# Placement of the joint value-weight products c2 and c4 within the first pair's output phase

A Trainium2 kernel in Tile, reviewed for correctness before it was run.

## The reference

~~~python
import numpy as np
import jax
import jax.numpy as jnp
def _softmax(x, axis=-1):
    return jax.nn.softmax(x, axis=axis)
def _gelu(x):
    return jax.nn.gelu(x, approximate=True)
def _silu(x):
    return jax.nn.silu(x)
def _sigmoid(x):
    return jax.nn.sigmoid(x)
def _layernorm(x, axis=-1, eps=1e-05):
    m = jnp.mean(x, axis=axis, keepdims=True)
    v = jnp.var(x, axis=axis, keepdims=True)
    return (x - m) / jnp.sqrt(v + eps)
def _scatter_add(tgt, idx, src, axis=0):
    return tgt.at[idx].add(src)
def _segment_sum(src, seg, n):
    return jax.ops.segment_sum(src, seg, n)
kernel_name = 'mk_pixart_seq_d1_seqx_r4_8f379d'
def setup_inputs(seed: int=0):
    np.random.seed(seed)
    _w = jnp.asarray
    def _rec_inputs():
        import jax
        import jax.numpy as jnp
        _rk = jax.random.key(seed)
        x = -0.0003929 + 0.9999 * jax.random.normal(jax.random.fold_in(_rk, 1), (8, 512, 256), jnp.float32)
        _lenS = 512 - jax.random.randint(jax.random.fold_in(_rk, 7), (8,), 0, max(1, 512 // 4) + 1, jnp.int32)
        _lenS2 = 64 - jax.random.randint(jax.random.fold_in(_rk, 8), (8,), 0, max(1, 64 // 4) + 1, jnp.int32)
        cond_1024 = 0.00782532 + 1.00527 * jax.random.normal(jax.random.fold_in(_rk, 11), (8, 256), jnp.float32)
        _ctx_1024P = jax.random.normal(jax.random.fold_in(_rk, 12), (8, 16, 256), jnp.float32)
        _ctx_1024c = jax.random.dirichlet(jax.random.fold_in(_rk, 512), 0.3 * jnp.ones((16,), jnp.float32), (8, 64))
        _ctx_1024t = jnp.einsum('bsk,bkd->bsd', _ctx_1024c, _ctx_1024P)
        _ctx_1024t = _ctx_1024t * jax.lax.rsqrt(jnp.mean(jnp.square(_ctx_1024t)) + 1e-12) * 0.953939
        ctx_1024 = -0.000761806 + 0.999296 * (_ctx_1024t + 0.3 * jax.random.normal(jax.random.fold_in(_rk, 612), (8, 64, 256), jnp.float32))
        return (x, cond_1024, ctx_1024)
    x, cond_1024, ctx_1024 = _rec_inputs()
    def _L0_xcond_setup():
        import jax, jax.numpy as jnp
        import numpy as np
        H = 256
        RH = 2 * H
        E = 3
        B, T, P = (8, 512, 64)
        LN_EPS = 1e-05
        def _layer_norm(x, gamma, beta):
            mu = jnp.mean(x, axis=-1, keepdims=True)
            var = jnp.mean(jnp.square(x - mu), axis=-1, keepdims=True)
            return (x - mu) * jax.lax.rsqrt(var + LN_EPS) * gamma + beta
        key = jax.random.key(seed)
        ks = jax.random.split(key, 24)
        s = lambda fan_in: 1.0 / np.sqrt(fan_in)
        inp = {'mix_hidden_states': jax.random.normal(ks[0], (B, T, H), jnp.float32), 'global_anchor': jax.random.normal(ks[1], (B, H), jnp.float32), 'prototype_bank': jax.random.normal(ks[2], (B, P, H), jnp.float32), 'ln_gamma': jnp.ones((H,), jnp.float32), 'ln_beta': jnp.zeros((H,), jnp.float32), 'Wq': jax.random.normal(ks[3], (H, H), jnp.float32) * s(H), 'Wk': jax.random.normal(ks[4], (H, H), jnp.float32) * s(H), 'Wv': jax.random.normal(ks[5], (H, H), jnp.float32) * s(H), 'router_W': jax.random.normal(ks[6], (3 * H, E), jnp.float32) * s(3 * H), 'router_b': jnp.zeros((E,), jnp.float32), 'e_w1': jax.random.normal(ks[7], (E, 3 * H, RH), jnp.float32) * s(3 * H), 'e_b1': jnp.zeros((E, RH), jnp.float32), 'e_w2': jax.random.normal(ks[8], (E, RH, H), jnp.float32) * s(RH), 'e_b2': jnp.zeros((E, H), jnp.float32), 'gate_w1': jax.random.normal(ks[9], (3 * H, H), jnp.float32) * s(3 * H), 'gate_b1': jnp.zeros((H,), jnp.float32), 'gate_w2': jax.random.normal(ks[10], (H, H), jnp.float32) * s(H), 'gate_b2': jnp.zeros((H,), jnp.float32), 'out_w': jax.random.normal(ks[11], (H, H), jnp.float32) * s(H), 'out_b': jnp.zeros((H,), jnp.float32)}
        return inp
    _L0_xcond_all = _L0_xcond_setup()
    _L0_xcond_in = {k: v for k, v in _L0_xcond_all.items() if k in ('ln_gamma', 'ln_beta', 'Wq', 'Wk', 'Wv', 'router_W', 'router_b', 'e_w1', 'e_b1', 'e_w2', 'e_b2', 'gate_w1', 'gate_b1', 'gate_w2', 'gate_b2', 'out_w', 'out_b')}
    del _L0_xcond_all
    return {'x': x, 'cond_1024': cond_1024, 'ctx_1024': ctx_1024, 'L0_xcond_ln_gamma': _L0_xcond_in['ln_gamma'], 'L0_xcond_ln_beta': _L0_xcond_in['ln_beta'], 'L0_xcond_Wq': _L0_xcond_in['Wq'], 'L0_xcond_Wk': _L0_xcond_in['Wk'], 'L0_xcond_Wv': _L0_xcond_in['Wv'], 'L0_xcond_router_W': _L0_xcond_in['router_W'], 'L0_xcond_router_b': _L0_xcond_in['router_b'], 'L0_xcond_e_w1': _L0_xcond_in['e_w1'], 'L0_xcond_e_b1': _L0_xcond_in['e_b1'], 'L0_xcond_e_w2': _L0_xcond_in['e_w2'], 'L0_xcond_e_b2': _L0_xcond_in['e_b2'], 'L0_xcond_gate_w1': _L0_xcond_in['gate_w1'], 'L0_xcond_gate_b1': _L0_xcond_in['gate_b1'], 'L0_xcond_gate_w2': _L0_xcond_in['gate_w2'], 'L0_xcond_gate_b2': _L0_xcond_in['gate_b2'], 'L0_xcond_out_w': _L0_xcond_in['out_w'], 'L0_xcond_out_b': _L0_xcond_in['out_b']}
def reference(x, cond_1024, ctx_1024, L0_xcond_ln_gamma, L0_xcond_ln_beta, L0_xcond_Wq, L0_xcond_Wk, L0_xcond_Wv, L0_xcond_router_W, L0_xcond_router_b, L0_xcond_e_w1, L0_xcond_e_b1, L0_xcond_e_w2, L0_xcond_e_b2, L0_xcond_gate_w1, L0_xcond_gate_b1, L0_xcond_gate_w2, L0_xcond_gate_b2, L0_xcond_out_w, L0_xcond_out_b):
    import jax
    import jax.numpy as jnp
    def _L0_xcond_ref(mix_hidden_states, global_anchor, prototype_bank, ln_gamma, ln_beta, Wq, Wk, Wv, router_W, router_b, e_w1, e_b1, e_w2, e_b2, gate_w1, gate_b1, gate_w2, gate_b2, out_w, out_b):
        import jax, jax.numpy as jnp
        import numpy as np
        H = 256
        RH = 2 * H
        E = 3
        B, T, P = (8, 512, 64)
        LN_EPS = 1e-05
        def _layer_norm(x, gamma, beta):
            mu = jnp.mean(x, axis=-1, keepdims=True)
            var = jnp.mean(jnp.square(x - mu), axis=-1, keepdims=True)
            return (x - mu) * jax.lax.rsqrt(var + LN_EPS) * gamma + beta
        x = mix_hidden_states
        nx = _layer_norm(x, ln_gamma, ln_beta)
        q = nx @ Wq
        k = prototype_bank @ Wk
        v = prototype_bank @ Wv
        scores = jnp.einsum('bth,bph->btp', q, k) * H ** (-0.5)
        weights = jax.nn.softmax(scores, axis=-1)
        evidence = jnp.einsum('btp,bph->bth', weights, v)
        anchor = jnp.broadcast_to(global_anchor[:, None, :], nx.shape)
        combined = jnp.concatenate([nx, evidence, anchor], axis=-1)
        router_logits = combined @ router_W + router_b
        router_probs = jax.nn.softmax(router_logits, axis=-1)
        h = jax.nn.silu(jnp.einsum('btc,ecr->bter', combined, e_w1) + e_b1)
        expert_out = jnp.einsum('bter,erh->bteh', h, e_w2) + e_b2
        routed = jnp.sum(expert_out * router_probs[..., None], axis=-2)
        g = jax.nn.sigmoid(jax.nn.silu(combined @ gate_w1 + gate_b1) @ gate_w2 + gate_b2)
        refined_delta = g * (routed @ out_w + out_b)
        return x + refined_delta
    x = _L0_xcond_ref(x, cond_1024, ctx_1024, L0_xcond_ln_gamma, L0_xcond_ln_beta, L0_xcond_Wq, L0_xcond_Wk, L0_xcond_Wv, L0_xcond_router_W, L0_xcond_router_b, L0_xcond_e_w1, L0_xcond_e_b1, L0_xcond_e_w2, L0_xcond_e_b2, L0_xcond_gate_w1, L0_xcond_gate_b1, L0_xcond_gate_w2, L0_xcond_gate_b2, L0_xcond_out_w, L0_xcond_out_b)
    return x
_drawn_inputs = setup_inputs
def setup_inputs(seed=0):
    import zlib
    import numpy as np
    out = dict(_drawn_inputs(seed))
    spreads = {'L0_xcond_ln_gamma': (1.0, 0.2),
     'L0_xcond_ln_beta': (0.0, 0.622),
     'L0_xcond_router_b': (0.0, 0.8),
     'L0_xcond_e_b1': (0.0, 0.41),
     'L0_xcond_e_b2': (0.0, 0.1),
     'L0_xcond_gate_b1': (0.0, 0.8),
     'L0_xcond_gate_b2': (0.0, 0.8),
     'L0_xcond_out_b': (0.0, 0.1)}
    factors = {}
    for name, (base, spread) in spreads.items():
        noise = np.random.default_rng([zlib.crc32(name.encode()), seed]).standard_normal(out[name].shape)
        drawn = base * np.exp(spread * noise) if base else spread * noise
        out[name] = jnp.asarray(drawn.astype(out[name].dtype))
    for name, factor in factors.items():
        out[name] = (out[name] * factor).astype(out[name].dtype)
    return out
~~~

## The kernel before

This version passed the check below.

Parts that the change does not touch are left out, as marked.

~~~python
from contextlib import ExitStack
import concourse.bass as bass
import concourse.tile as tile
from concourse import mybir
from concourse.masks import make_identity
from concourse._compat import with_exitstack
F32 = mybir.dt.float32
AF = mybir.ActivationFunctionType
ALU = mybir.AluOpType
AX = mybir.AxisListType
PSUM = bass.MemoryType.PSUM
@with_exitstack
def kernel_body(
    ctx: ExitStack,
    tc: tile.TileContext,
    x: bass.AP,
    cond: bass.AP,
    context: bass.AP,
    ln_gamma: bass.AP,
    ln_beta: bass.AP,
    Wq: bass.AP,
    Wk: bass.AP,
# ... lines 23 to 36 left out
):
    nc = tc.nc
    P = 128
    B, T, H = x.shape
    CT = context.shape[1]
    E, C3, RH = e_w1.shape
    KH = H // P
    NT = T // P
    RC = RH // P
    NE = E * RC
    NCH = NE + H // P
    G0 = E * RH
    R0 = G0 + H
    ED = E - 1
    NP = B // 2
    LN_EPS = 1e-5
    SCALE = float(H) ** -0.5
    const = ctx.enter_context(tc.tile_pool(name="const", bufs=1))
    dram = ctx.enter_context(tc.tile_pool(name="dram", bufs=2, space=bass.MemoryType.DRAM))
    setup = ctx.enter_context(tc.tile_pool(name="setup", bufs=2))
    xpool = ctx.enter_context(tc.tile_pool(name="xpool", bufs=2))
    npool = ctx.enter_context(tc.tile_pool(name="npool", bufs=2))
    work = ctx.enter_context(tc.tile_pool(name="work", bufs=2))
    hpool = ctx.enter_context(tc.tile_pool(name="hpool", bufs=1))
    psum = ctx.enter_context(tc.tile_pool(name="psum", bufs=1, space=PSUM))
    spare = []
    bank_of = {}
    def bank(i, name):
        ps = psum.tile([P, 512], F32, tag=f"b{i}", name=name)
# ... lines 66 to 73 left out
    def h_tile(i, g, name):
        return hpool.tile([P, RC, T], F32, tag=f"h{i}{g}", name=name)
    ident = const.tile([P, P], F32, tag="ident", name="ident")
    make_identity(nc, ident)
    eps_t = const.tile([P, 1], F32, tag="eps_t", name="eps_t")
    warm_t = const.tile([P, 1], F32, tag="warm_t", name="warm_t")
# ... lines 80 to 82 left out
    TB = 32
    NH = T // 2
    NJ = NH // TB
    SIDES = [(i, h) for i in range(2) for h in range(2)]
# ... lines 87 to 92 left out
    def load_x(b):
        x_sb[b] = xpool.tile([P, NT, H], F32, tag="x", name=f"x_{b}")
# ... lines 95 to 102 left out
    def load_x_blocks(b):
        S["xb", b] = xpool.tile([P, KH, T], F32, tag="xb", name=f"xb_{b}")
# ... lines 105 to 109 left out
    NX = B * CT // P
    HK = KH * RH
# ... lines 112 to 126 left out
    NL = 2 * P + H
# ... lines 128 to 137 left out
    NR = NE + 5 * KH + E * KH
    anchor = slice(2 * H, 3 * H)
    rb_c = const.tile([ED, 2], F32, tag="rb_c", name="rb_c")
# ... lines 141 to 161 left out
    rwd = const.tile([P, 3 * KH, ED], F32, tag="rwd", name="rwd")
    w1 = const.tile([P, 2 * KH, R0 + ED], F32, tag="w1", name="w1")
    ws = const.tile([P, 3, R0 // (2 * P), P], F32, tag="ws", name="ws")
# ... lines 165 to 195 left out
    cols = const.tile([P, NR], F32, tag="cols", name="cols")
# ... lines 197 to 202 left out
    QB = 32
    condT = const.tile([P, KH, QB], F32, tag="condT", name="condT")
    nc.gpsimd.memset(condT, 0.0)
    vT = const.tile([P, KH, B * CT], F32, tag="vT", name="vT")
    mr = const.tile([P, KH, B, CT], F32, tag="mr", name="mr")
# ... lines 208 to 217 left out
    gg = const.tile([P, H], F32, tag="gg", name="gg")
# ... lines 219 to 290 left out
    rbias = const.tile([P, NP, ED], F32, tag="rbias", name="rbias")
    def row_half(i):
        return slice(i * CT, (i + 1) * CT)
    rbd = dram.tile([2, NP, ED], F32, tag="rbd", name="rbd")
# ... lines 295 to 325 left out
    def store_router_rows(j):
        S["vrd", j] = dram.tile([2, ED, CT], F32, tag="vrd", name=f"vrd_{j}")
# ... lines 328 to 331 left out
    def spread_router_rows(j):
        vrd = S.pop(("vrd", j))
        S["vr", j] = work.tile([P, ED, 2, TB], F32, tag="vr", name=f"vr_{j}", bufs=1)
# ... lines 335 to 339 left out
    abias = const.tile([P, NCH, B], F32, tag="abias", name="abias")
    ar = {}
    def anchor_rows(g):
# ... lines 343 to 351 left out
        ar[g] = setup.tile([P, n * QB], F32, tag="ar", name=f"ar_{g}")
# ... lines 353 to 362 left out
    w2o = const.tile([P, NE, H], F32, tag="w2o", name="w2o")
    w2s = const.tile([P, 3, NE // 2, P], F32, tag="w2s", name="w2s")
    b2o = const.tile([P, KH, E], F32, tag="b2o", name="b2o")
    b2T = const.tile([P, KH, QB], F32, tag="b2T", name="b2T")
    nc.gpsimd.memset(b2T, 0.0)
    ow_sb = const.tile([P, KH, H], F32, tag="ow_sb", name="ow_sb")
    gw2_sb = const.tile([P, KH, H], F32, tag="gw2_sb", name="gw2_sb")
    gw2s = const.tile([P, 3, P], F32, tag="gw2s", name="gw2s")
# ... lines 371 to 410 left out
    def second_bias():
# ... lines 412 to 419 left out
        blocks = setup.tile([P, KH * QB], F32, tag="ar", name="b2b")
# ... lines 421 to 427 left out
    S = {}
# ... lines 429 to 432 left out
    def statistics(b, t0, t1):
        j, i = b // 2, b % 2
        if b % 2 == 0 and t0 == 0:
            S["mv", j] = work.tile([P, 2, NT, nc.vector.BN_AGGR_DIM], F32, tag="mv", name=f"mv_{j}")
        for t in range(t0, t1):
            st = work.tile([P, nc.vector.BN_STATS_DIM], F32, tag="st", name=f"st_{b}_{t}")
# ... lines 439 to 441 left out
    def deviation(b):
        aggregate()
        j, i = b // 2, b % 2
        S["sd", b] = work.tile([P, NT], F32, tag="sd", name=f"sd_{b}")
        nc.scalar.activation(S["sd", b], S["mv", j][:, i, :, 1], AF.Sqrt, bias=eps_t)
    def normalize(b, t0=0, t1=NT):
        mv = S["mv", b // 2][:, b % 2]
        if t0 == 0:
            S["rstd", b] = work.tile([P, NT], F32, tag="rstd", name=f"rstd_{b}")
# ... lines 451 to 467 left out
    def transpose_x(b, banks):
        S["nxT", b] = npool.tile([P, KH, T], F32, tag="nxT", name=f"nxT_{b}")
# ... lines 470 to 476 left out
    def logits(j):
        if ("lg", j) not in S:
            S["lg", j] = work.tile([P, E, NJ], F32, tag="lg", name=f"lg_{j}")
            nc.gpsimd.memset(S["lg", j][:, 0, :], 0.0)
        return S["lg", j]
    def router_part(b, t0=0, t1=NT):
        j, a = b // 2, b % 2
        lg = logits(j)
        junk = work.tile([P, H], F32, tag="pv", name=f"junk_{b}", bufs=1)
        sums = lg[:, 2, a * NT : (a + 1) * NT]
        if j == 0:
            sums = work.tile([P, NT], F32, tag="ls", name=f"ls_{b}")
# ... lines 489 to 498 left out
    def store_x(b):
        j, a = b // 2, b % 2
        if a == 0:
            S["xd", j] = dram.tile([2, T, H], F32, tag="xd", name=f"xd_{j}")
        for i, h in SIDES:
            nc.sync.dma_start(tile_rows(S["xd", j][i], a, h), S["xn", b][side(i, h), :, :])
    def regroup_x(b):
        xg = work.tile([P, KH, T], F32, tag="xg", name=f"xg_{b}", bufs=1)
        load_blocks(xg, S["xd", b // 2][b % 2])
        S["xg", b] = xg
    def transpose_blocks(b):
        xg = S.pop(("xg", b))
        nxT = npool.tile([P, KH, T], F32, tag="nxT", name=f"nxT_{b}")
# ... lines 512 to 515 left out
    def combine_x(j, engine, ts=range(4)):
        b11, b21, b12, b22 = (S["nxT", 2 * j + i][:, k, :] for i in range(2) for k in range(KH))
        if 0 in ts:
            S["T", j] = work.tile([P, 3, T], F32, tag="T", name=f"T_{j}", bufs=1)
# ... lines 520 to 524 left out
    def scores(j):
# ... lines 526 to 536 left out
        w = work.tile([P, 2, NJ, TB], F32, tag="w", name=f"w_{j}", bufs=1)
# ... lines 538 to 542 left out
        mx = work.tile([P, NJ], F32, tag="mx", name=f"mx_{j}")
        nc.vector.tensor_reduce(mx, tokens, AX.XY, ALU.max)
        sm = work.tile([P, NJ], F32, tag="sm", name=f"sm_{j}")
# ... lines 546 to 550 left out
        nmx = work.tile([P, NJ], F32, tag="nmx", name=f"nmx_{j}")
# ... lines 552 to 563 left out
    def softmax(j):
        w, sm = S["w", j], S.pop(("sm", j))
        rs = work.tile([P, NJ], F32, tag="rs", name=f"rs_{j}")
        nc.vector.reciprocal(rs, sm)
        nc.vector.tensor_tensor(w, w, by_token(rs), ALU.mult)
    def turn_weights(j):
        wT, w = work.tile([P, T], F32, tag="wT", name=f"wT_{j}", bufs=1), S["w", j]
# ... lines 571 to 577 left out
    def router_logits(j):
        w, lg, vr = S["w", j], S["lg", j], S["vr", j]
        le = work.tile([P, ED, NJ], F32, tag="le", name=f"le_{j}")
        for e in range(ED):
            pv = work.tile([P, 2, NJ, TB], F32, tag="pv", name=f"pv_{j}_{e}", bufs=1)
# ... lines 583 to 592 left out
        mx = work.tile([P, NJ], F32, tag="rmx", name=f"rmx_{j}")
# ... lines 594 to 597 left out
    def router_exp(j):
        S["ex", j] = work.tile([P, E, NJ], F32, tag="ex", name=f"ex_{j}")
        nc.scalar.activation(S["ex", j], S.pop(("lg", j)), AF.Exp)
    pr = const.tile([P, TB], F32, tag="pr", name="pr")
    nc.gpsimd.memset(pr, 0.0)
    def router(j):
        ex = S.pop(("ex", j))
        sm = work.tile([P, NJ], F32, tag="rsm", name=f"rsm_{j}")
        nc.vector.tensor_reduce(sm, ex.rearrange("p e j -> p j e"), AX.X, ALU.add)
        rs = work.tile([P, NJ], F32, tag="rrs", name=f"rrs_{j}")
# ... lines 608 to 612 left out
    def spread_probabilities(j):
        n = E * NJ
        prT = work.tile([P, TB], F32, tag="prT", name=f"prT_{j}", bufs=1)
        nc.vector.transpose(prT, pr)
        pd = dram.tile([len(SIDES), E * NH], F32, tag="pd", name=f"pd_{j}")
# ... lines 618 to 621 left out
        S["pb", j] = work.tile([P, 2, 2, E, NH], F32, tag="pb", name=f"pb_{j}", bufs=1)
# ... lines 623 to 627 left out
    def value_weights(j, g, copy=nc.scalar.copy, whole=True):
        if ("vw", j) not in S:
            S["vw", j] = work.tile([P, R0 + ED], F32, tag="vw", name=f"vw_{j}", bufs=1)
# ... lines 631 to 650 left out
    V = {}
    def values_together(e, point):
# ... lines 653 to 668 left out
        def home(tag, *names):
            t = work.tile([P, T], F32, tag=tag, name=f"v_{names[0]}", bufs=2 if tag == "yb" else 1)
            n = len(names)
            for m, name in enumerate(names):
                V[name] = t[:, m * (T // n) : (m + 1) * (T // n)]
            return t
        def pair_of(pool, shape, tag, *names):
            t = pool.tile(shape, F32, tag=tag, name=f"v_{names[0]}").rearrange("p a b -> p (a b)")
            V[names[0]], V[names[1]] = t[:, :T], t[:, T:]
        def multiply(c, lhsT, rhs, n=None):
            if n is not None:
                V[c] = bank(n, f"ps_v{c}")
            product(V[c], lhsT, rhs, start=n is not None)
        def single(c, lhsT, rhs, dst):
            ps = misc(f"ps_v{c}")
            product(ps, lhsT, rhs, start=True)
            nc.scalar.copy(dst, ps)
        def read(c, dst, sign=1):
            if sign > 0:
                nc.scalar.copy(dst, V[c])
            else:
                nc.scalar.mul(dst, V[c], -1.0)
        def vector(dst, c, op):
            nc.vector.tensor_tensor(dst, dst, V[c], op)
        at = e, point
        if at == (0, "A"):
            home("yb", "F1")
            home("r21", "G1")
            load("F1", 1, 0)
            load("G1", 0, 0)
        elif at == (0, "B"):
            added("F1", 1, 1)
        elif at == (1, "S"):
            home("r11", "F3")
            pairs = home("w", "a9", "a1", "a11", "a7").rearrange("p (n c) -> p n c", c=P)
            home("yb", "na4", "na2", "a5", "a3")
            pair_of(xpool, [P, KH, T], "xb", "t5", "t21")
            pair_of(xpool, [P, KH, T], "xb", "t6", "t22")
            home("r12", "t1")
            home("r22", "t31")
            nc.scalar.copy(V["F3"], V["F1"])
            added("F3", 0, 0)
            added("G1", 1, 0)
            every = vT[:, :, P:].rearrange("p k (n c) -> p k n c", c=P)
            add(V["a5"], v(1, 1), v(2, 1))
            sub(pairs[:, :3, :], every[:, 0, :, :], every[:, 1, :, :])
            sub(V["na4"], v(2, 1), v(3, 1))
            sub(V["na2"], V["na4"], v(2, 0))
            sub(V["a3"], V["a1"], V["a11"])
            add(V["a11"], V["a9"], V["a11"])
            add(V["a7"], v(1, 1), v(2, 0))
        elif at == (1, "A"):
            spares(7)
            single("c6", V["a5"], w(1, 2), V["t6"])
        elif at == (1, "B"):
            spares(7, 4, 6)
            multiply("c1", v(3, 1), w(1, 1), 5)
            read("c1", w(1, 1))
        elif at == (1, "C"):
            pair_of(xpool, [P, NT, H], "x", "F5", "Fb")
            pair_of(xpool, [P, NT, H], "x", "G3", "G2")
            load("G2", 1, 0)
            load("G3", 0, 0)
            multiply("c1", V["na2"], V["F3"])
            read("c1", V["t21"], -1)
            single("c5", V["na4"], V["G1"], V["t5"])
            added("F3", 0, 1)
            added("G2", 1, 2)
            added("G3", 0, 2)
        elif at == (1, "D"):
            multiply("c1", V["a1"], V["F1"])
            read("c1", V["t1"], -1)
            t = home("pv", "na8", "na6", "nv2", "na10").rearrange("p (n c) -> p n c", c=P)
            ahead = vT[:, 0, 2 * P :].rearrange("p (n c) -> p n c", c=P)
            nc.scalar.mul(t[:, 2:, :], ahead, -1.0)
            sub(t[:, :2, :], t[:, 2:, :], v(1, 0).unsqueeze(1).to_broadcast([P, 2, P]))
            sub(V["na10"], V["na10"], V["a9"])
        elif at == (1, "D late"):
            multiply("c1", V["a3"], w(0, 0))
            read("c1", w(1, 0), -1)
        elif at == (1, "E"):
            nc.scalar.copy(V["Fb"], V["G2"])
            added("Fb", 0, 0)
            summed(V["t1"], V["t5"])
            summed(V["t21"], V["t5"])
            added("G3", 0, 1)
        elif at == (2, "A"):
            nc.scalar.copy(V["F5"], V["F3"])
            added("F5", 0, 2)
            added("Fb", 0, 2)
        elif at == (2, "C"):
            nc.sync.dma_start(w(0, 0), V["t1"])
            multiply("c3", V["nv2"], V["F3"], 6)
            read("c3", V["t31"])
            summed(V["t21"], V["t31"])
        elif at == (2, "D"):
            multiply("c3", V["a7"], V["F5"])
            read("c3", V["t22"])
            added("F5", 1, 2)
            summed(V["t22"], V["t6"])
        elif at == (2, "E"):
            S["vw", 1] = work.tile([P, R0 + ED], F32, tag="vw", name="vw_1", bufs=1)
            V["G5"] = work.tile([P, 3, T], F32, tag="T", name="v_G5", bufs=1)[:, 0, :]
            multiply("c3", V["na8"], w(0, 2))
            read("c3", out(0))
            read("c3", out(2), -1)
        elif at == (E, "begin"):
            spares(4)
            nc.scalar.copy(V["G5"], V["Fb"])
            added("G5", 0, 1)
            multiply("c4", v(3, 0), w(0, 1), 7)
            vector(w(1, 1), "c4", ALU.add)
            nc.scalar.mul(w(0, 1), V["t21"], -1.0)
        elif at == (E, "P1"):
            multiply("c2", v(1, 1), V["F5"], 6)
            vector(out(2), "c2", ALU.add)
            read("c2", w(0, 2), -1)
            summed(w(0, 2), V["t22"])
        elif at == (E, "P5"):
            multiply("c2", V["na6"], V["Fb"])
            read("c2", out(1))
            multiply("c4", V["na10"], V["G5"])
            vector(out(0), "c2", ALU.subtract)
            vector(out(1), "c4", ALU.subtract)
        elif at == (E, "P6"):
            spares(4, 6)
            multiply("c4", V["a9"], V["G3"])
            vector(out(0), "c4", ALU.add)
        elif at == (E, "P2"):
            multiply("c4", V["a11"], V["G2"])
            nc.vector.tensor_tensor(w(1, 2), w(1, 0), V["c4"], ALU.add)
            nc.scalar.mul(w(1, 2), w(1, 2), -1.0)
    GROUPS = (NE // 2, *range(NE // 2))
    PAIRS = [(1 + 2 * e, 2 + 2 * e) for e in range(E)]
    Z_BANKS = ((5, 7), (0, 2), (5, 7))
    U, Z, Y = {}, {}, {}
    last_half, finished = {}, {}
    def product(ps, lhsT, rhs, start=False):
        return nc.tensor.matmul(ps, lhsT, rhs, start=start, stop=True, skip_group_check=not start)
    def half_product(ps, lhsT, rhs, half, start=False):
        prior_half, prior = last_half.get(ps.name, (half, None))
        if prior_half == half or start:
            ins = product(ps, lhsT, rhs, start)
        else:
            tag = bank_of[ps.name]
            if tag not in finished:
                finished[tag] = [tc.alloc_semaphore(f"half_{tag}"), 0]
            finished[tag][1] += 1
            prior.then_inc(finished[tag][0])
            group = f"half_{tag}_{finished[tag][1]}"
            tc.add_to_no_dep_group(group, prior.ins)
            tc.no_tile_sem_insts.add(prior.ins.name)
            nc.tensor.wait_ge(*finished[tag])
            ins = product(ps, lhsT, rhs, start)
            tc.declare_fence(ins.ins, group=group)
        last_half[ps.name] = half, ins
    def read_bank(ps):
        last_half.pop(ps.name, None)
    def fresh(j, e):
        for n, y, z in zip(PAIRS[e], (4, 6), Z_BANKS[e]):
            Y[n], Z[n] = bank(y, f"ps_y_{j}_{n}"), bank(z, f"ps_z_{j}_{n}")
    def evidence(j, groups, W=None):
        todo = []
        for n, new in groups:
            c = 2 * GROUPS[n]
            for i, ps in ((0, Y[n] if new else U[n]), (1, Z[n])):
                todo.append((ps, i, c + (i if new else 1 - i), new))
        if W is not None:
            c = 2 * GROUPS[0]
            todo[:0] = [(Y[0], 0, c, False), (Z[0], 1, c, False)]
            todo[4:4] = [(U[0], 0, c + 1, False), (W, 1, c + 1, True)]
        for ps, i, c, start in todo:
            half = slice(i * CT, (i + 1) * CT)
            product(ps, values(j, c)[half, c * P : (c + 1) * P], S["wT", j][half, :], start=start)
    def chunk(n, i, d):
        if n == 0:
            return S["hg", i, d]
        c = 2 * GROUPS[n] + d
        return S["h", i, c // RC][:, c % RC, :]
    def silu(j, n, i, d, src=None):
        c = 2 * GROUPS[n] + d
        h = chunk(n, i, d)
        nc.scalar.activation(
            h, h if src is None else src, AF.Silu, bias=abias[:, c, 2 * j + i : 2 * j + i + 1]
        )
    def add(n, i, d, part):
        h = chunk(n, i, d)
        nc.vector.tensor_tensor(h, h, part, ALU.add)
    def keep_part(n, i, d, part):
        nc.scalar.copy(chunk(n, i, d), part)
    def hidden(j, q, k, i):
        return S["h", i, 2 * q // RC][:, (2 * q + k) % RC, :]
    def nx_operands(j, n, which):
        q = GROUPS[n]
        c = 2 * q
        A, Bx, T_ = S["nxT", 2 * j], S["nxT", 2 * j + 1], S["T", j]
        def a(k, d):
            return w1[:, k, (c + d) * P : (c + d + 1) * P]
        dst, lhsT, rhs = {
            1: (U, a(0, 0), A[:, 0, :]),
            2: (Y, a(1, 0), A[:, 1, :]),
            3: (Z, ws[:, S4, q, :], Bx[:, 1, :]),
            4: (U, a(1, 1), T_[:, 2, :]),
            5: (Z, ws[:, S1, q, :], T_[:, 0, :]),
            6: (U, ws[:, S2, q, :], T_[:, 1, :]),
            7: (U, a(0, 1), Bx[:, 0, :]),
        }[which]
        return dst[n], lhsT, rhs
    def nx_product(j, n, which, start=False):
        product(*nx_operands(j, n, which), start=start)
    late = []
    def weigh_early(n):
        late.append((n, 0, 0))
    def weigh_rest(n):
        late.extend(((n, 1, 1), (n, 0, 1), (n, 1, 0), (n, None, None)))
    def weigh(j, most):
        for m, i, d in late[:most]:
            weigh_chunk(j, m, i, d)
        del late[:most]
    def weigh_chunk(j, m, i, d):
        q = GROUPS[m]
        if d is None:
            b12 = hidden(j, q, 0, 1)
            nc.vector.tensor_tensor(b12, b12, hidden(j, q, 0, 0), ALU.subtract)
        else:
            h = by_side(hidden(j, q, d, i))
            nc.vector.tensor_tensor(h, h, S["pb", j][:, i, :, 2 * q // RC, :], ALU.mult)
    def gate_layer(j, steps):
        n = 0
        for i in range(2):
            for k in range(KH):
                S["hg", i, k] = hpool.tile([P, T], F32, tag=f"hg{i}{k}", name=f"hg_{2 * j + i}_{k}")
        U[n], Z[n], Y[n] = (bank(i, f"ps_{u}_{j}_{n}") for i, u in ((0, "u"), (2, "z"), (3, "y")))
        nx_product(j, n, 1, True)
        keep_part(n, 0, 0, U[n])
        if j == 0:
            anchor_columns(E)
            anchor_columns(0)
        spares(7, 5)
        nx_product(j, n, 5, True)
        keep_part(n, 1, 1, Z[n])
        for step in steps.get("gate first", ()):
# ... lines 911 to 925 left out
        W = bank(1, f"ps_w_{j}")
# ... lines 927 to 940 left out
    def expert_layer(j, e, steps):
        a, b = PAIRS[e]
        def run(point):
            for step in steps.get((e, point), ()):
                step()
        if e:
# ... lines 947 to 1007 left out
    SLOTS = (
        "Y.0 W.0 | vw",
        "P2.2 P5.2 | r a00.0",
        "P1.1 Z.1 | w11.0 s00.0 s11.0",
        "P4.0 Z.2 | st0.0",
        "U.0 P1.1 | st0.1 st0.2",
        "P5.2 Z.0 | k00.1 st0.3",
        "P1.2 P4.0 | k11.2 a10.0",
        "P2.3 P5.1 | st1.0 s10.0 st1.1 s01.0",
        "Y.2 P1.2 | st1.2",
        "P2.1 V.2 | st1.3 k00.2 g0 dev",
        "P6.1 P2.2 | g1",
        "P1.3 P3.2 | a00.2",
        "P6.2 P6.1 | g2 g3",
        "P3.2 P1.3 | k10.1 nm0.0",
        "Y.1 P5.3 | nm0.1 k00.3 nm0.2",
        "P5.1 Z.3 | nm0.3 xd0 s00.2 nm1.0 nm1.1",
        "Y.3 P6.2 | k11.1 nm1.2 nm1.3 xd1 xb0 xg xb1",
        "P7.1 P2.1 | w00.2 k10.2 lg0.0",
        "P5.3 P2.3 | a10.2",
        "P6.3 P7.1 | a00.1 s10.2 a00.3 k11.3",
        "P7.2 V.1 | a11.1 s00.1",
        "P1.4 P6.3 | w10.2 s00.3 w00.1",
        "Y.4 P7.2 | s11.1 w00.3 k10.3",
        "P1.6 P1.4 | a11.2",
        "U.1 P3.3 | w11.1 s11.2 lg0.1 k00.4",
        "P4.1 V.3 | w11.2",
        "U.2 P1.6 | lg0.2 lg0.3",
        "P4.2 P4.1 | lg1.0 k00.6 lg1.1",
        "P6.4 P3.1 | s01.1 lg1.2 lg1.3",
        "P7.3 P4.2 | w01.1",
        "P3.1 P6.4 | df.2 s01.2",
        "P6.6 P7.3 | w01.2 k10.4 a10.1",
        "P3.3 P5.6 | a11.3 s10.1",
        "P1.5 P6.6 | a10.3 s11.3 w10.1",
        "P7.4 Z.6 | s10.3 w11.3 k10.6",
        "P2.4 P1.5 | w10.3",
        "P4.3 P5.5 | df.1 k00.5 df.3",
        "U.3 P2.4 |",
        "P5.6 Z.5 | a00.4",
        "P6.5 P4.3 | s00.4 k11.6 w00.4",
        "P7.6 Z.4 | s01.3",
        "P5.5 P6.5 | w01.3",
        "P2.5 P7.6 | k10.5 k11.5",
        "Y.5 P3.6 | a11.6",
        "Y.6 P7.4 | s11.6 w11.6",
        "P7.5 P5.4 |",
        "P4.6 V.5 |",
        "P5.4 P7.5 |",
        "U.6 P3.5 | k11.4 a11.5",
        "P2.6 V.6 | a11.4 s11.5 s11.4 w11.5",
        "P3.5 P2.5 | w11.4",
        "P4.5 V.4 | a10.5",
        "U.5 P2.6 | a00.5 s10.5 s00.5",
        "U.4 P3.4 | w10.5 a00.6",
        "P4.4 P4.5 | w00.5 s00.6",
# ... lines 1064 to 1066 left out
    LATE = (
# ... lines 1068 to 1071 left out
    HOME = {
# ... lines 1073 to 1076 left out
    def half_layers(j):
        W = {}
# ... lines 1079 to 1088 left out
        def nx_role(kind):
            return {"2": "Y", "3": "Z", "5": "Z"}.get(kind[1], "U")
        def half(token, k):
            kind, n = token.split(".")
            n = int(n)
# ... lines 1094 to 1118 left out
        def step(token):
# ... lines 1120 to 1137 left out
            if kind[0] == "k":
                part = Z[n] if d and i else U[n]
                keep_part(n, i, d, part)
                read_bank(part)
            elif kind == "w11" and not n:
                add(n, 1, 1, W[0])
                read_bank(W[0])
            elif kind[0] == "w":
                weigh_chunk(j, n, i, d)
            elif kind[0] == "a":
                part = {(0, 0): Y, (1, 1): U, (1, 0): Z}[i, d][n]
                add(n, i, d, part)
                read_bank(part)
            elif kind == "s01":
                silu(j, n, 0, 1, U[n])
                read_bank(U[n])
# ... lines 1154 to 1159 left out
        for slot in SLOTS:
            products, steps = slot.split("|")
            for k, token in enumerate(products.split()):
                half(token, k)
            for token in steps.split():
                step(token)
        S["late", j] = [lambda t=tokens: [step(x) for x in t.split()] for tokens in LATE]
    gate_sums = {}
    def gate_differences(j, steps=range(4)):
        (b11, b12), (b21, b22) = [[S["hg", i, k] for i in range(2)] for k in range(2)]
        if 0 in steps:
            gate_sums[j] = [
                work.tile([P, T], F32, tag=tag, name=f"g_{name}_{j}", bufs=n)
# ... lines 1173 to 1179 left out
    def outputs(j, steps):
        last = j == NP - 1
        def run(point):
            for step in steps.get(point, ()):
                step()
        hg = [[S["hg", i, k] for i in range(2)] for k in range(2)]
        (b11, b12), (b21, b22) = hg
        gw = [[gw2_sb[:, k, i * P : (i + 1) * P] for k in range(2)] for i in range(2)]
        def scratch_x(tag):
            return work.tile([P, T], F32, tag=tag, name=f"g_{tag}_{j}", bufs=1)
# ... lines 1190 to 1214 left out
        gate(1, 1, g22, u)
        run("begin")
        weigh_last()
        run("gate")
        NQ = NE // 2
        pb = S["pb", j]
        def a(q, i, k):
            return w2o[:, 2 * q + k, i * P : (i + 1) * P]
        def experts(ps, lhs, k, i, start=False, point=None):
            for q in range(NQ):
                if point is not None and q == NQ // 2:
                    run(point)
                product(ps, lhs(q), hidden(j, q, k, i), start=start and q == 0)
        def combo(s):
# ... lines 1229 to 1237 left out
        def bias_sum(role, i, row):
            r = work.tile([P, T], F32, tag=role, name=f"{role}_{j}", bufs=1)
# ... lines 1240 to 1258 left out
        def finish(r, ps, i, row):
            yb = work.tile([P, T], F32, tag="yb", name=f"yb_{2 * j + row}_{i}")
# ... lines 1261 to 1265 left out
        def finish_early(r, i, row):
            xb = S["xb", 2 * j + row][:, i, :]
            yb = work.tile([P, T], F32, tag="yb", name=f"yb_{2 * j + row}_{i}")
# ... lines 1269 to 1288 left out
        keep(r11, u)
        run("P1")
        experts(z, combo(S1), 0, 1, start=True)
        subtract((0, 1), ((1, 1), (0, 1)))
        keep(r22, z)
        subtract((0, 0), ((0, 1), (0, 0)))
        run("P5")
        experts(u, combo(S2), 0, 1)
        keep(r12, u)
        run("P6")
        if j + 1 < NP:
            experts(y, lambda q: a(q, 0, 1), 1, 0, start=True, point="P2 half")
            finish(r11, y, 0, 0)
            run("P2")
            subtract((0, 1), ((1, 0), (0, 1)))
            experts(u, lambda q: a(q, 1, 0), 0, 0)
# ... lines 1305 to 1313 left out
        def turn_rest(r):
            rest = work.tile([P, 2, NT, P], F32, tag="xg", name="rest", bufs=1)
# ... lines 1316 to 1342 left out
        y = work.tile([P, NT, P], F32, tag="yb", name="y_rows")
        for t in range(NT):
            finish_rows(y[:, t, :], rest, tokens[t], t, nc.sync if t % 2 else nc.scalar)
    with tc.manual_schedule(engines=None):
# ... lines 1347 to 1351 left out
        for d in range(2):
            half = slice(d * NX // 2, (d + 1) * NX // 2)
            nc.sync.dma_start(ctx_sb[:, half, :], ctx_rows[:, half, :])
        nc.sync.dma_start(wv_sb, pairs_of(Wv))
        load_table(AF.Sqrt)
# ... lines 1357 to 1376 left out
        deviation(1)
        small_transposes()
        router_weights()
        normalize(1)
        project(wkqT, ctxT, keep_m, "m")
        transpose_x(0, (misc, misc))
        load_router_column()
        value_weights(0, E)
        transpose_x(1, (misc, either))
        router_anchor()
        anchor_rows(E)
        store_router_rows(0)
        store_router_anchor()
        combine_weights(E)
        load_table(AF.Exp)
        combine_x(0, nc.vector, (0, 1))
        scores(0)
        anchor_rows(0)
        combine_x(0, nc.gpsimd, (2,))
        router_column()
        spread_router_bias()
        combine_weights(0)
        spread_router_rows(0)
        sum_weights(0)
        softmax(0)
        turn_weights(0)
        late_scratch()
        load_anchor(1)
        load_anchor(2)
        nc.sync.dma_start(ow_sb, rows_of(out_w))
        nc.sync.dma_start(gw2_sb, rows_of(gate_w2))
        load_second(0)
        for j in range(NP):
            within, between = {}, {}
            def put(where, n, step, *args):
                where.setdefault(n, []).append(lambda: step(*args))
            if j == 0:
                for e, points in enumerate(("AB", "SABCDE", "ACDE")):
                    for point in points:
                        put(within, (e, point), values_together, e, point)
                put(within, "gate first", value_weights, 0, 0, nc.scalar.copy, False)
                put(within, "gate early", value_differences, 0, 0)
                put(within, "gate early", value_weights, 0, 1, nc.scalar.copy, False)
                put(within, "gate", load_table, AF.Silu)
                put(within, (0, "S"), combine_x, 0, nc.vector, (3,))
                put(within, (0, "S"), value_differences, 0, 1)
                put(within, (0, "S"), router_part, 0)
                put(within, (0, "A"), router_part, 1)
                put(within, (0, "A"), load_x, 2)
                put(within, (0, "A"), load_x, 3)
                put(within, (0, "B"), combine_weights, 1)
                put(within, (0, "B"), combine_weights, 2)
                put(within, (0, "B"), combine_gate)
                put(within, (0, "A"), router_logits, 0)
                put(within, (0, "A"), load_second, 1)
                put(within, (0, "C"), transpose_second, 0)
                put(within, (0, "C"), value_weights, 0, 2)
                put(within, (0, "C"), anchor_rows, 1)
                put(within, (0, "C"), anchor_columns, 1)
                put(within, (0, "C"), anchor_rows, 2)
                put(within, (0, "C"), second_bias)
                put(within, (0, "C"), router_exp, 0)
                put(within, (0, "D"), router, 0)
                put(within, (0, "C"), load_second, 2)
                put(within, (0, "D"), second_layer, 0)
                put(within, (0, "D"), spread_probabilities, 0)
                put(within, (0, "D"), combine_second, 0)
                put(within, (1, "A"), transpose_second, 1)
                put(within, (1, "B"), second_layer, 1)
                put(within, (1, "B"), combine_second, 1)
                put(within, (1, "C"), transpose_second, 2)
                put(within, (1, "C"), anchor_columns, 2)
                put(within, (1, "D"), second_layer, 2)
                put(within, (1, "D"), combine_second, 2)
                put(within, (1, "D"), values_together, 1, "D late")
            if j == 0:
                put(within, (2, "A"), gate_differences, 0)
            if j + 1 < NP:
                b0, b1 = 2 * j + 2, 2 * j + 3
                if j + 2 < NP:
                    put(between, "begin" if j else "P7", load_x, b0 + 2)
                    put(between, "begin" if j else "P7", load_x, b1 + 2)
                if j == 0:
                    put(between, "P6", load_x_blocks, 0)
                    put(between, "P6", load_x_blocks, 1)
                if j == 0:
                    for b in (b0, b1):
                        put(within, (0, "D"), statistics, b, 0, NT)
                    for b in (b0, b1):
                        put(within, (1, "S"), deviation, b)
                    for b in (b0, b1):
                        put(within, (1, "S"), normalize, b)
                        put(within, (1, "S"), store_x, b)
                    put(within, (1, "C"), regroup_x, b0)
                    put(within, (1, "B"), router_part, b0)
                    put(within, (1, "B"), router_part, b1)
                put(between, "begin", transpose_blocks, b0)
                put(between, "gate", regroup_x, b1)
                put(between, "begin", value_weights, j + 1, E)
                put(between, "begin", store_router_rows, j + 1)
                put(between, "begin", spread_router_rows, j + 1)
                put(between, "P5", transpose_blocks, b1)
                put(between, "P2 half", scores, j + 1)
                put(between, "P2 half", combine_x, j + 1, nc.gpsimd)
                put(between, "P7", softmax, j + 1)
                put(between, "P7", turn_weights, j + 1)
                put(between, "P7", router_logits, j + 1)
                if j:
                    put(between, "P5", value_differences, j + 1, 0)
                    put(between, "P3", value_differences, j + 1, 2)
                else:
                    put(between, "P7", value_differences, 1, 0)
                    put(between, "P3", value_differences, 1, 2)
                put(between, "P3", router_exp, j + 1)
            if j == 0:
                for point in ("begin", "P1", "P5", "P6", "P2"):
                    put(between, point, values_together, E, point)
            gate_layer(j, within)
            if j:
                half_layers(j)
            else:
                for e in range(E):
                    expert_layer(j, e, within)
            outputs(j, between)
_INS = ["x", "cond_1024", "ctx_1024"] + [
    "L0_xcond_" + n
    for n in (
        "ln_gamma", "ln_beta", "Wq", "Wk", "Wv", "router_W", "router_b", "e_w1", "e_b1", "e_w2",
        "e_b2", "gate_w1", "gate_b1", "gate_w2", "gate_b2", "out_w", "out_b",
    )
]
_OUTS = [((8, 512, 256), "float32")]
def kernel(**inputs):
    import numpy as _np
    import concourse.bacc as _bacc
    import concourse.tile as _tile
    from concourse import mybir as _mybir
    from concourse.bass_utils import run_bass_kernel_spmd as _run
    nc = _bacc.Bacc("TRN2", target_bir_lowering=False, num_devices=1)
    arrays, args = {}, []
    for name in _INS:
        a = _np.ascontiguousarray(inputs[name])
        arrays[f"in_{name}_dram"] = a
        args.append(nc.dram_tensor(f"in_{name}_dram", a.shape, _mybir.dt.from_np(a.dtype), kind="ExternalInput").ap())
    for i, (shape, dtype) in enumerate(_OUTS):
        dt = _mybir.dt.from_np(_np.dtype(dtype))
        args.append(nc.dram_tensor(f"out_{i}_dram", shape, dt, kind="ExternalOutput").ap())
    with _tile.TileContext(nc) as tc:
        kernel_body(tc, *args)
    r = _run(nc, [arrays], core_ids=[0])
    got = tuple(r.results[0][f"out_{i}_dram"] for i in range(len(_OUTS)))
    return got[0]
~~~

## The change

For the first pair, the output phase interleaves the last products of the joint value-weight computation with the expert products. The change moves the c2/c4 group from point "P5" to "P6" and the `a9`·`G3` product from "P6" to "P2 half", while the `a11`·`G2` product stays at "P2". This spreads the extra tensor and vector work more evenly between the expert products. The arithmetic and the order of accumulation in banks 6 and 7 stay as they were.

~~~diff
--- before.py
+++ after.py
@@ -783,16 +783,16 @@
             multiply("c2", v(1, 1), V["F5"], 6)
             vector(out(2), "c2", ALU.add)
             read("c2", w(0, 2), -1)
             summed(w(0, 2), V["t22"])
-        elif at == (E, "P5"):
+        elif at == (E, "P6"):
             multiply("c2", V["na6"], V["Fb"])
             read("c2", out(1))
             multiply("c4", V["na10"], V["G5"])
             vector(out(0), "c2", ALU.subtract)
             vector(out(1), "c4", ALU.subtract)
-        elif at == (E, "P6"):
             spares(4, 6)
+        elif at == (E, "P2 half"):
             multiply("c4", V["a9"], V["G3"])
             vector(out(0), "c4", ALU.add)
         elif at == (E, "P2"):
             multiply("c4", V["a11"], V["G2"])
@@ -1488,9 +1488,9 @@
                     put(between, "P7", value_differences, 1, 0)
                     put(between, "P3", value_differences, 1, 2)
                 put(between, "P3", router_exp, j + 1)
             if j == 0:
-                for point in ("begin", "P1", "P5", "P6", "P2"):
+                for point in ("begin", "P1", "P6", "P2 half", "P2"):
                     put(between, point, values_together, E, point)
             gate_layer(j, within)
             if j:
                 half_layers(j)
~~~

## The check

The check is the build for the chip, then a run in the instruction-level simulator with its race detector on. The run must end, and the outputs must be finite and agree with the reference within bounds. The ways it can end:

A. it passes
B. a data race: two accesses to the same memory (SBUF, PSUM or DRAM) that nothing orders, a PSUM bank conflict among them
C. a semaphore race: a wait that different increments can meet, or an increment or clear that is not ordered with a wait and can change what the wait sees
D. deadlock or hang: instructions wait on each other for ever, whether the build finds the cycle, the simulator stops, or the run times out
E. NaN or inf turns up in an output or on the way
F. wrong values: finite, but they differ from the reference by more than the check allows
G. a read of memory that was never written or still holds another tile's data, or an access out of bounds
H. the build refuses the kernel: no space, an operand or instruction that the hardware rules do not allow, or a check of the builder such as low-precision accumulation
I. the chip stops the program with an error

## The review, before the run

**Order of the points.** `outputs` runs "P5", the S2 experts, `keep(r12, u)`, then "P6". It then runs the y experts with "P2 half" in their middle, `finish(r11, y, 0, 0)` and "P2". The registration list was updated to match the new points, so every branch is called once. The chains stay in order: c2 is `F5` then `na6`; c4 is `w(0,1)`, `na10`, `a9`, `a11`.

**Banks.** c2 holds bank 6 from "P1". `spares(4, 6)` still follows its last read, `vector(out(0), "c2", ALU.subtract)`, and precedes `scores(1)`. Bank 7 is not handed out as a spare at these points. The transposes at "P5" still run under `spares(4)`. Safe.

**Reused slots, one tag at a time.**
- `T` holds `G5`, last read at "P6". `combine_x(1)` takes the tag at "P2 half". Safe.
- `pv` holds `na6` and `na10`. The next owner in the code shown is `router_logits(1)` at "P7". Safe.
- `x` holds `Fb`, `F5`, `G3` and `G2`. `load_x` comes at "P7". Safe.
- `xb` holds `t21` and `t22`, last read at "P1". `load_x_blocks` comes at "P6". Safe.
- `w` has `bufs=1` and holds `a9`, `a1`, `a11` and `a7`. `scores(1)` at "P2 half" allocates its own `tag="w"` tile, while `a11` is still read at "P2". This is the doubtful place.

**The `w` slot in the old version.** `w_1` cannot be written until every reader of the old tile is done, and the last reader is the matmul `multiply("c4", V["a11"], V["G2"])` at "P2". That matmul accumulates onto V["c4"] in bank 7, so it must wait for the previous VectorE read of c4. That read sat at "P6", ahead of `scores(1)` in VectorE order. VectorE stalled at the new `w`, TensorE ran ahead through the experts to the `a11` product, the slot was freed, and work went on. One slot was enough.

**The `w` slot in the new version.** The steps at "P2 half" run in the order they were put: `scores`, `combine_x`, then `values_together`, which is appended last. VectorE order is now:
1. the work of `scores(1)` on `w_1`;
2. `vector(out(0), "c4", ALU.add)` for the `a9` product;
3. `finish` and the "P2" operation.

TensorE order is: scores products, `a9` product, remaining y experts, `a11` product. The waits are then:
- VectorE item 1 needs the `w` slot, so it needs the `a11` matmul to finish.
- The `a11` matmul overwrites the c4 that VectorE item 2 reads, so it needs item 2 to finish.
- Item 2 stands behind item 1 in the VectorE queue.

That closes a cycle with no exit. A second `w` buffer, or putting the `a9` step ahead of `scores`, would break it.

**What the cycle rests on.** First, VectorE must touch `w_1` inside `scores`. The body is partly hidden. The layout `[P, 2, NJ, TB]` with TB = 32 matches 32×32 VectorE block transposes, and `tensor_reduce(mx, tokens, AX.XY, ALU.max)` appears to read a view of `w`. If only ScalarE wrote `w`, through an Exp with `nmx` as bias, VectorE would not block. Second, VectorE must keep the written order. The whole schedule sits in `with tc.manual_schedule(engines=None)`, which reads as program order on all engines. If ready VectorE work could overtake, item 2 would go first and the kernel would pass.

**Other checks.** No semaphore was added; `half_product` and its `wait_ge` are untouched. Shapes, dtypes and signs are unchanged. Moving `out(0)` and `out(1)` later is harmless because no visible reader of these `vw` columns falls between the old and new points. Uninitialised reads are unlikely, since `read("c2", out(1))` still precedes `vector(out(1), "c4", …)`.

**Least trust:** the single `w` slot between `scores(1)` at "P2 half" and the `a11` product at "P2".

Chances: A 17%, B 2%, C 1%, D 74%, E 0.5%, F 2%, G 2%, H 1%, I 0.5%.

Forecast: D

## The result

The version deadlocked.

~~~text
DeadlockException: Deadlock detected!
Tile w_1_1113 (needed by I-1114, InstStreamTranspose from kernel.py::540) is waiting for a slot of tag 'w' of pool 'work' (bufs=1); all of that tag's slots are held by v_a9_686.
If the tiles on a line above must be live at the same time, raise bufs= for their tag or give some of them another tag.
  line 1524, in kernel: with _tile.TileContext(nc) as tc:
~~~

## The repair

A later version passed the same check. Against the failing version:

~~~diff
--- before.py
+++ after.py
@@ -769,39 +769,41 @@
         elif at == (2, "E"):
             S["vw", 1] = work.tile([P, R0 + ED], F32, tag="vw", name="vw_1", bufs=1)
             V["G5"] = work.tile([P, 3, T], F32, tag="T", name="v_G5", bufs=1)[:, 0, :]
             multiply("c3", V["na8"], w(0, 2))
             read("c3", out(0))
             read("c3", out(2), -1)
         elif at == (E, "begin"):
             spares(4)
             nc.scalar.copy(V["G5"], V["Fb"])
+            nc.scalar.copy(V["na8"], V["a9"])
+            nc.scalar.copy(V["nv2"], V["a11"])
             added("G5", 0, 1)
             multiply("c4", v(3, 0), w(0, 1), 7)
             vector(w(1, 1), "c4", ALU.add)
             nc.scalar.mul(w(0, 1), V["t21"], -1.0)
         elif at == (E, "P1"):
             multiply("c2", v(1, 1), V["F5"], 6)
             vector(out(2), "c2", ALU.add)
             read("c2", w(0, 2), -1)
             summed(w(0, 2), V["t22"])
         elif at == (E, "P6"):
             multiply("c2", V["na6"], V["Fb"])
             read("c2", out(1))
             multiply("c4", V["na10"], V["G5"])
             vector(out(0), "c2", ALU.subtract)
             vector(out(1), "c4", ALU.subtract)
             spares(4, 6)
         elif at == (E, "P2 half"):
-            multiply("c4", V["a9"], V["G3"])
+            multiply("c4", V["na8"], V["G3"])
             vector(out(0), "c4", ALU.add)
         elif at == (E, "P2"):
-            multiply("c4", V["a11"], V["G2"])
+            multiply("c4", V["nv2"], V["G2"])
             nc.vector.tensor_tensor(w(1, 2), w(1, 0), V["c4"], ALU.add)
             nc.scalar.mul(w(1, 2), w(1, 2), -1.0)
     GROUPS = (NE // 2, *range(NE // 2))
     PAIRS = [(1 + 2 * e, 2 + 2 * e) for e in range(E)]
     Z_BANKS = ((5, 7), (0, 2), (5, 7))
     U, Z, Y = {}, {}, {}
     last_half, finished = {}, {}
     def product(ps, lhsT, rhs, start=False):
         return nc.tensor.matmul(ps, lhsT, rhs, start=start, stop=True, skip_group_check=not start)
~~~

## Which parts matter

Each of these was run through the same check:

- only the part of the repair at lines 778 to 778 (from `added("G5", 0, 1)`) of the failing version: deadlocked, as before
- only the part of the repair at lines 795 to 798 (from `multiply("c4", V["a9"], V["G3"])`) of the failing version: gave wrong values ("output 0 (8, 512, 256): relative error 6.115e-02 (under 2e-2 is asked for); farthest at (7, 213, 149): 1.7352986335754395 for -0.18426142632961273")

## Why

The fault is where the `a9` product now stands relative to `scores(1)`, while tag `w` of pool `work` has one slot.

**The slot.** `home("w", "a9", "a1", "a11", "a7")` puts four operands in one tile, `v_a9`. `scores(1)` allocates the next tile of that tag, `tag="w", name=f"w_{j}", bufs=1`. The last reader of the old tile is `multiply("c4", V["a11"], V["G2"])` at "P2".

**Code order.** The "P2 half" steps run as they were put: `scores`, `combine_x`, then `values_together`, which is registered by the later loop. So the waiter, the VectorE transpose that first writes `w_1`, comes first. After it come the `a9` matmul, `vector(out(0), "c4", ALU.add)`, and at "P2" the `a11` matmul. The holder, `v_a9`, was filled long before, but two of its readers stand after the waiter.

**The cycle.**
1. The transpose waits for the slot, so for the `a11` matmul.
2. The `a11` matmul accumulates onto c4, the bank that `vector(out(0), "c4", ALU.add)` reads, so it waits for that read.
3. That read is on VectorE, behind the transpose.

The tool names the first link: `w_1_1113` is needed by an `InstStreamTranspose`, and the slots "are held by v_a9_686".

**Why the earlier version passed.** There too the `a11` product came after `scores(1)`. But the c4 read after `a9` stood at "P6", ahead of the transpose, so TensorE could reach the `a11` product alone and free the slot. A later reader was not fatal; a later reader that needed VectorE work queued behind the transpose was.

**The repair.** At "begin" it copies `a9` into `na8` and `a11` into `nv2`, and the late products read the copies. `nv2` is last used at (2, "C") and `na8` at (2, "E"), so both are dead by then. They lie in the `pv` tile, whose next user in the code shown is `router_logits(1)` at "P7". The last reads of `v_a9` become the ScalarE copies at "begin", well before `scores(1)`. This is a cure: the long hold on the slot is gone and the products are unchanged.

**The runs of parts.** The copies alone deadlocked as before, since the late products still read `v_a9`. The new operands alone ended with wrong values: the hold was broken, but `na8` and `nv2` kept their older contents, `-ahead - v(1,0)` and `-ahead`. So the operand change removes the deadlock and the copies make it correct. No hunk of the repair is unrelated.

**Not settled.** The message names only the waiter and the holder; the `a11` matmul in link 1 and links 2 and 3 are read from the code, and most of `scores` is left out. The parts were run as whole hunks. By the cycle above, redirecting only `a11` should suffice, because the `a9` matmul needs nothing from VectorE after the transpose; redirecting only `a9` should not. Running the `a9` step before `scores` should also break the cycle. The first two are not run.

## On a chip

The build refuses the kernel, so no program reaches a chip. If the same orders and waits were emitted, the kernel would hang there: the Trainium skill, "TensorE: Matmul & The Clock Gate", says VectorE's queue is strictly first in, first out, so the c4 read could not overtake the blocked transpose. This was not run.

## The review in hindsight

The review was right in letter and cause. The deciding step was to list the "P2 half" steps in the order they were put, with `values_together` "appended last", and to compare both versions engine by engine. That explained why one slot had been enough while the c4 read sat at "P6", and why it no longer was.

It named two conditions it could not close from the code: that VectorE writes `w_1` inside `scores`, and that VectorE keeps the written order. The tool confirmed the first by naming an `InstStreamTranspose` as the waiter. The deadlock is consistent with the second. The first of its remedies, a second `w` buffer, is one the tool also offers, but whether there is space for it is not run. No real flaw shows in the argument.

## What to carry to other kernels

When a step moves past the point where a one-slot tag is taken again, list the old tile's remaining readers and ask what each of them waits for. A reader on another engine may come later in the code, as the passing version shows; check whether it, or anything ahead of it in its own queue, needs work queued behind the new tile's first write. When operands are moved to another tile to free a slot, both the copy and the redirected reads are needed: here the copies alone still deadlocked and the reads alone gave wrong values.
